# A change to a kernel

A Trainium2 kernel in raw Bass. Each change is traced through the code before it is run; then its result is given, and at the end why.

## The inputs

The reference program's inputs, by name, type and shape:

~~~text
x: float32 [6250, 256]
src: int32 [200000]
dst: int32 [200000]
edge_weight: float32 [200000]
node_vec: float32 [6250]
L0_gnn_gat_w: float32 [256, 256]
L0_gnn_gat_a_src: float32 [4, 64]
L0_gnn_gat_a_tgt: float32 [4, 64]
L0_gnn_gat_b: float32 [256]
L0_gnn_ln_local_g: float32 [256]
L0_gnn_ln_local_b: float32 [256]
L0_gnn_ln_global_g: float32 [256]
L0_gnn_ln_global_b: float32 [256]
L0_gnn_ln2_g: float32 [256]
L0_gnn_ln2_b: float32 [256]
L0_gnn_in_proj_w: float32 [512, 256]
L0_gnn_conv_w: float32 [256, 4]
L0_gnn_conv_b: float32 [256]
L0_gnn_x_proj_w: float32 [48, 256]
L0_gnn_dt_proj_w: float32 [256, 16]
L0_gnn_dt_proj_b: float32 [256]
L0_gnn_A_log: float32 [256, 16]
L0_gnn_D_param: float32 [256]
L0_gnn_out_proj_w: float32 [256, 256]
L0_gnn_wl: float32 [256, 256]
L0_gnn_wg: float32 [256, 256]
L0_gnn_ff1_w: float32 [512, 256]
L0_gnn_ff1_b: float32 [512]
L0_gnn_ff2_w: float32 [256, 512]
L0_gnn_ff2_b: float32 [256]
L0_ffn_Wg: float32 [256, 8]
L0_ffn_bg: float32 [8]
L0_ffn_W1: float32 [8, 256, 512]
L0_ffn_b1: float32 [8, 512]
L0_ffn_W2: float32 [8, 512, 256]
L0_ffn_b2: float32 [8, 256]
~~~

## The kernel

This version passes the check below. Parts that the changes do not touch are left out, as marked.

~~~python
from contextlib import ExitStack
import numpy as np
import concourse.bass as bass
from concourse import mybir
ALU = mybir.AluOpType
ACT = mybir.ActivationFunctionType
F32 = mybir.dt.float32
BF16 = mybir.dt.bfloat16
I32 = mybir.dt.int32
AX_X = mybir.AxisListType.X
RMAX = bass.bass_isa.ReduceOp.max
P = 128
N, D, E = 6250, 256, 200000
NT = -(-N // P)
# ... lines 15 to 28 left out
DC = 1564
DB = 34
NS, DR, CONV = 16, 16, 4
# ... lines 32 to 50 left out
def from_sixteen(sp, w, dram, *sems):
    for n, x in enumerate(sems):
        sp.dma_start(dram["spare"][n], w["iota"][0:16, 0:16]).then_inc(x, 16)
# ... lines 54 to 64 left out
class Steps:
    def __init__(self, eng, sem, i=0, per=0, first=1):
        self.eng, self.sem, self.i, self.per, self.n, self.first = eng, sem, i, per, 0, first
    def __call__(self, ins, wait=True):
        self.n += 1
        ins.then_inc(self.sem, 1)
        if wait:
            self.wait()
        return ins
    def wait(self):
        self.eng.wait_ge(self.sem, self.first + self.i * self.per + self.n)
    def end(self):
        assert self.n == self.per, (self.sem, self.n, self.per)
def build(nc, a, out):
    ctx = ExitStack()
    with ctx:
        def keep(name, shape, dt=F32):
            return ctx.enter_context(nc.sbuf_tensor(name, shape, dt))
        held = []
        def sem(name):
            held.append(nc.alloc_semaphore(name=name))
            return held[-1]
        def stage(run, *more):
            run(nc, sem, w, *more)
# ... lines 89 to 92 left out
        w = {
            "iota": keep("iota", [P, 512]), "part": keep("part", [P, 1]), "ident": keep("ident", [P, P]),
            "before": keep("before", [P, P]), "ones": keep("ones", [P, P]),
# ... lines 96 to 102 left out
            "sorted_x": nc.dram_tensor("sorted_x", [NP + 2 * TC, D], F32).ap(),
# ... lines 104 to 110 left out
        with nc.sbuf_tensor("XN", [P, NT, D], F32) as XN:
# ... lines 112 to 115 left out
        with nc.sbuf_tensor("ACC", [P, NT, ROW], F32) as ACC, nc.sbuf_tensor("emax", [P, NH], F32) as emax, \
                nc.sbuf_tensor("tile_score", [P, NT, 3 * NH], F32) as tile_score:
# ... lines 118 to 121 left out
def experts_of_nodes(nc, stage, w, a, dram, out):
    with nc.sbuf_tensor("W1", [P, NE, KD, HID], F32) as W1, nc.sbuf_tensor("W2", [P, NE, HT, D], F32) as W2, \
            nc.sbuf_tensor("B1", [P, NE, HID], F32) as B1, nc.sbuf_tensor("B2", [P, NE, D], F32) as B2, \
            nc.sbuf_tensor("slot_of", [P, NT, TOP], I32) as slot_of, \
            nc.sbuf_tensor("expert_of", [1, ET], I32) as expert_of:
        w.update(W1=W1, W2=W2, B1=B1, B2=B2, slot_of=slot_of, expert_of=expert_of)
# ... lines 128 to 130 left out
def constants(nc, sem, w):
    drawn, step = sem("iota_drawn"), sem("const_step")
    from_one(nc, drawn, step)
    with nc.sbuf_tensor("iota_i", [P, 512], I32) as iota_i, nc.sbuf_tensor("part_i", [P, 1], I32) as part_i, \
            nc.Block() as block:
        @block.gpsimd
        def _(pool):
            nc.gpsimd.iota(iota_i[:], pattern=[[1, 512]], base=0, channel_multiplier=0).then_inc(drawn, 1)
            nc.gpsimd.iota(part_i[:], pattern=[[1, 1]], base=0, channel_multiplier=1).then_inc(drawn, 1)
        @block.vector
        def _(dve):
            done = Steps(dve, step)
            dve.wait_ge(drawn, 1 + 2)
            done(nc.vector.tensor_copy(w["iota"][:], iota_i[:]))
            done(nc.vector.tensor_copy(w["part"][:], part_i[:]))
            done(nc.vector.memset(w["ones"][:], 1.0))
            done(nc.vector.tensor_scalar(w["ident"][:], w["iota"][:, 0:P], w["part"][:, 0:1], None, ALU.is_equal))
            done(nc.vector.tensor_scalar(w["before"][:], w["iota"][:, 0:P], w["part"][:, 0:1], None, ALU.is_lt))
def project(nc, sem, w, a, dram):
    loaded = [sem(f"x_loaded{j}") for j in range(TG)]
    w_loaded, scaled, stats, root = sem("gat_w_loaded"), sem("x_scaled"), sem("x_stats"), sem("x_root")
    turned, turned_sb, rows, rows_sb = sem("xn_turned"), sem("xn_turned_sb"), sem("proj_rows"), sem("proj_rows_sb")
    stored = [sem(f"table_stored{j}") for j in range(TG)]
    passed = sem("passed")
    wv, wv_sb, eps_set, kept = sem("score_weights"), sem("score_weights_sb"), sem("eps_set1"), sem("score_kept")
    with ExitStack() as ctx:
        sb = lambda n, s, t=F32: ctx.enter_context(nc.sbuf_tensor(n, s, t))
        ps = lambda n, s: ctx.enter_context(nc.psum_tensor(n, s, F32))
# ... lines 159 to 168 left out
        from_one(nc, scaled, stats, root, turned, turned_sb, rows, rows_sb, wv, wv_sb, eps_set, kept)
        block = ctx.enter_context(nc.Block())
        @block.sync
        def _(sp):
# ... lines 173 to 175 left out
            with sp.Fori(0, NT // TG) as i:
                for j in range(TG):
                    sp.wait_ge(scaled, 1 + i * TG)
                    sp.dma_start(X[:, j, :], x_t[bass.ds(i, 1), j, :, :].rearrange("o p d -> p (o d)")).then_inc(loaded[j], 16)
        @block.vector
        def _(dve):
# ... lines 182 to 185 left out
            with dve.Fori(0, NT // TG) as i:
                done = Steps(dve, stats, i, 2 * TG + 1)
                for j in range(TG):
                    dve.wait_ge(loaded[j], i * 16 + 16)
                    done(nc.vector.bn_stats(S6[:, j, :], X[:, j, :]), wait=False)
                for j in range(TG):
                    if j == 0:
                        done.wait()
                        apart(dve, passed)
                    done(nc.vector.bn_aggr(MV[:, j, :], S6[:, j, :]), wait=False)
# ... lines 196 to 198 left out
                for j in range(TG):
                    at = w["XN"][:, bass.ds(i * TG + j, 1), :].rearrange("p o d -> p (o d)")
                    nc.vector.tensor_scalar(at, X[:, j, :], MV[:, j, 0:1], RS[:, j:j + 1],
                                            ALU.subtract, ALU.mult)
                    dve.wait_ge(turned, 1 + i * TG)
                    nc.vector.tensor_scalar(XS[:, j, :], X[:, j, :], MV[:, j, 0:1], RS[:, j:j + 1],
                                            ALU.subtract, ALU.mult).then_inc(scaled, 1)
                for j in range(TG):
                    dve.wait_ge(rows, 1 + i * TG + j + 1)
                    dve.wait_ge(stored[j], 16 + i * 16)
                    nc.vector.tensor_copy(TR[:, j, :], pR[j % 2][:]).then_inc(rows_sb, 1)
                dve.wait_ge(rows_sb, 1 + i * TG + TG)
                nc.vector.tensor_copy(w["score"][:, bass.ds(i * TG, TG), :], TR[:, :, D:]).then_inc(kept, 1)
                dve.wait_ge(kept, 1 + i + 1)
        @block.scalar
        def _(act):
            act.wait_ge(eps_set, 1 + 1)
            with act.Fori(0, NT // TG) as i:
                act.wait_ge(stats, 1 + i * (2 * TG + 1) + 2 * TG)
                nc.scalar.activation(SD[:], MV[:, :, 1], ACT.Sqrt, bias=eps[:, 0:1]).then_inc(root, 1)
                for j in range(TG):
                    act.wait_ge(turned, 1 + i * TG + j + 1)
# ... lines 221 to 223 left out
        def _(pe):
# ... lines 225 to 231 left out
            with pe.Fori(0, NT // TG) as i:
                def turn(j):
                    pe.wait_ge(scaled, 1 + i * TG + j + 1)
                    pe.wait_ge(turned_sb, 1 + i * TG + max(j - 1, 0))
                    for k in range(KD):
                        mm = nc.tensor.transpose(pT[j % 2][:, k, :], XS[:, j, k * P:(k + 1) * P], w["ident"][:])
                    mm.then_inc(turned, 1)
                def rows_of(j):
                    pe.wait_ge(turned_sb, 1 + i * TG + j + 1)
                    pe.wait_ge(rows_sb, 1 + i * TG + max(j - 1, 0))
                    for k in range(KD):
                        mm = nc.tensor.matmul(pR[j % 2][:], XT[:, j % 2, k, :], WX[:, k, :],
                                              start=k == 0, stop=k == KD - 1)
                    mm.then_inc(rows, 1)
                for j in range(TG):
                    turn(j)
                    if j:
                        rows_of(j - 1)
                rows_of(TG - 1)
        @block.gpsimd
        def _(pool):
            from_sixteen(pool, w, dram, *stored)
            with pool.Fori(0, NT // TG) as i:
                for j in range(TG):
                    pool.wait_ge(rows_sb, 1 + i * TG + j + 1)
                    pool.dma_start(t_t[bass.ds(i, 1), j, :, :].rearrange("o p d -> p (o d)"),
                                   TR[:, j, 0:ROW]).then_inc(stored[j], 16)
            for j in range(TG):
                pool.wait_ge(stored[j], 16 + 16 * NT // TG)
def degrees(nc, sem, w, a, dram):
    loaded, split, hot, hot_used, keyed, stored = (sem(f"deg_{n}") for n in (
        "loaded", "split", "hot", "hot_used", "keyed", "stored"))
    with ExitStack() as ctx:
        sb = lambda n, s, t=F32: ctx.enter_context(nc.sbuf_tensor(n, s, t))
        src, hi_i, lo_i = sb("dg_src", [P, DC], I32), sb("dg_hi", [P, DC], I32), sb("dg_lo", [P, DC], I32)
        hi, lo, iota = sb("dg_hif", [P, DC], BF16), sb("dg_lof", [P, DC], BF16), sb("dg_iota", [P, P], BF16)
        HA, HB = sb("dg_ha", [P, 2, DB, SRC_HI], BF16), sb("dg_hb", [P, 2, DB, SRC_LO], BF16)
        noise, key = sb("dg_noise", [SRC_HI, SRC_LO]), sb("dg_key", [SRC_HI, SRC_LO])
        count = ctx.enter_context(nc.psum_tensor("dg_count", [SRC_HI, SRC_LO], F32))
        from_one(nc, split, hot, hot_used, keyed)
        block = ctx.enter_context(nc.Block())
        @block.sync
        def _(sp):
            sp.dma_start(src[:], a["src"][0:P * DC].rearrange("(p c) -> p c", p=P)).then_inc(loaded, 16)
            sp.dma_start(noise[:], a["noise"].rearrange("(r c) -> r c", c=SRC_LO)).then_inc(loaded, 16)
            sp.wait_ge(keyed, 1 + 1)
            sp.dma_start(dram["degree"].rearrange("(r c) -> r c", c=SRC_LO), key[:]).then_inc(stored, 16)
            sp.wait_ge(stored, 16)
        @block.vector
        def _(dve):
            done = Steps(dve, split)
            dve.wait_ge(loaded, 32)
            nc.vector.memset(HA[:, 0], 0.0)
            nc.vector.memset(HB[:, 0], 0.0)
            done(nc.vector.tensor_scalar(hi_i[:], src[:], 6, None, ALU.arith_shift_right), wait=False)
            done(nc.vector.tensor_scalar(lo_i[:], src[:], SRC_LO - 1, None, ALU.bitwise_and), wait=False)
            done(nc.vector.tensor_copy(iota[:], w["iota"][:, 0:P]))
            done(nc.vector.tensor_copy(hi[:], hi_i[:]), wait=False)
            done(nc.vector.tensor_copy(lo[:], lo_i[:]))
            with dve.Fori(0, DC // (2 * DB)) as i:
                for b in range(2):
                    dve.wait_ge(hot_used, 1 + (i * 2 + b + 1 if b == 0 else i * 2 + 1))
                    at = bass.ds((i * 2 + b) * DB, DB)
                    nc.vector.tensor_tensor(HA[:, b], iota[:, 0:SRC_HI].unsqueeze(1).to_broadcast([P, DB, SRC_HI]),
                                            hi[:, at].unsqueeze(2).to_broadcast([P, DB, SRC_HI]), ALU.is_equal)
                    nc.vector.tensor_tensor(HB[:, b], iota[:, 0:SRC_LO].unsqueeze(1).to_broadcast([P, DB, SRC_LO]),
                                            lo[:, at].unsqueeze(2).to_broadcast([P, DB, SRC_LO]),
                                            ALU.is_equal).then_inc(hot, 1)
            dve.wait_ge(hot_used, 1 + DC // DB + 1)
            nc.vector.tensor_tensor(key[:], count[:], noise[:], ALU.add).then_inc(keyed, 1)
        @block.tensor
        def _(pe):
            pe.wait_ge(split, 1 + 5)
            nc.tensor.matmul(count[:], HA[:, 0, 0, :], HB[:, 0, 0, :], start=True, stop=False,
                             skip_group_check=True).then_inc(hot_used, 1)
            with pe.Fori(0, DC // (2 * DB)) as i:
                for b in range(2):
                    pe.wait_ge(hot, 1 + i * 2 + b + 1)
                    for c in range(DB):
                        mm = nc.tensor.matmul(count[:], HA[:, b, c, :], HB[:, b, c, :], start=False, stop=False,
# ... lines 312 to 324 stand in the diff
        @block.sync
        def _(sp):
            sp.dma_start(KB[:], dram["degree"].partition_broadcast(P)).then_inc(loaded, 16)
            sp.dma_start(KR[:], dram["degree"].rearrange("(t p) -> t p", p=P)).then_inc(loaded, 16)
            sp.dma_start(dram["xn"].rearrange("(t p) d -> p t d", p=P), w["XN"][:]).then_inc(kept, 16)
            sp.wait_ge(blank, 1 + 2)
            sp.dma_start(dram["sorted_x"][NP:, :].rearrange("(r p) d -> p r d", p=RB), Z[:]).then_inc(kept, 16)
            sp.dma_start(dram["routed_x"].rearrange("(t p) d -> p t d", p=P), ZR[:].unsqueeze(1).to_broadcast([P, ET, D])
                         ).then_inc(kept, 16)
            sp.wait_ge(kept, 48)
        @block.tensor
# ... lines 336 to 341 stand in the diff
            nc.vector.memset(Z[:], 0.0).then_inc(blank, 1)
            nc.vector.memset(ZR[:], 0.0).then_inc(blank, 1)
            nc.vector.memset(R[:, 0, 0:1], 0.0)
# ... lines 345 to 363 stand in the diff
            pool.wait_ge(placed, 1 + 1)
            for t in range(NT):
                pool.indirect_dma_start(
                    out=dram["sorted_x"], in_=w["XN"][:, t, :], in_offset=None,
                    out_offset=bass.IndirectOffsetOnAxis(ap=w["rank"][:, t:t + 1], axis=0)).then_inc(stored, 16)
            pool.wait_ge(stored, 16 * NT)
def layers(nc, sem, w, a, dram):
    with ExitStack() as ctx:
        sb = lambda n, s, t=F32: ctx.enter_context(nc.sbuf_tensor(n, s, t))
        srcT, dstT = sb("eg_src", [P, QT * P, NJ], I32), sb("eg_dst", [P, QT * P, NJ])
        tile_of = sb("eg_tile", [1, QT * P], I32)
        pair_tables(nc, sem, w, a, srcT, dstT, tile_of)
        both_loops(nc, sem, w, a, dram, srcT, dstT, tile_of)
def pair_tables(nc, sem, w, a, srcT, dstT, tile_of):
    loaded, step, below, turned, gathered, picked, most = (sem(f"pt_{n}") for n in (
        "loaded", "step", "below", "turned", "gathered", "picked", "most"))
    copied = sem("pt_copied")
    with ExitStack() as ctx:
        sb = lambda n, s, t=F32: ctx.enter_context(nc.sbuf_tensor(n, s, t))
        ps = lambda n, s: ctx.enter_context(nc.psum_tensor(n, s, F32))
        B = NT - 1
        VI, VF, TH = sb("pt_vi", [B, ES], I32), sb("pt_vf", [B, ES]), sb("pt_th", [B, 2])
        LE, BK, AT = sb("pt_le", [B, ES]), sb("pt_bk", [B, 1]), sb("pt_at", [B, 1])
        GE = sb("pt_ge", [B, QT * P])
        KC, CC, CI = sb("pt_kc", [P, QT]), sb("pt_cc", [P, QT]), sb("pt_ci", [P, QT], I32)
        QC = sb("pt_qc", [P, QT])
        GI, GF = sb("pt_gi", [P, 2, QT, SC], I32), sb("pt_gf", [P, 2, QT, SC])
        top, top_all = sb("pt_top", [P, NH]), sb("pt_topa", [P, NH])
        pRow, pCol = ps("pt_prow", [1, QT * P]), ps("pt_pcol", [P, QT])
        pT = [ps(f"pt_pt{b}", [P, NJ, P]) for b in range(4)]
        from_one(nc, step, below, turned, picked, most, copied)
        block = ctx.enter_context(nc.Block())
        score, TSC = w["score"], w["tile_score"]
        @block.sync
        def _(sp):
            sp.dma_start(VI[:], a["last_dst"].partition_broadcast(B)).then_inc(loaded, 16)
        @block.vector
        def _(dve):
            done = Steps(dve, step)
            done(nc.vector.tensor_reduce(top[:], score[:, :, 0:NH].rearrange("p t h -> p h t"), AX_X, ALU.max))
            dve.wait_ge(loaded, 16)
            done(nc.vector.tensor_copy(VF[:], VI[:]))
            done(nc.vector.tensor_scalar(TH[:, 0:1], w["part"][0:B, 0:1], float(P), float(P), ALU.mult, ALU.add))
            done(nc.vector.tensor_scalar(LE[:], VF[:], TH[:, 0:1], 0.0, ALU.is_lt, ALU.add, accum_out=BK[:]))
            done(nc.vector.tensor_tensor(AT[:], BK[:], w["part"][0:B, 0:1], ALU.add))
            nc.vector.tensor_scalar(GE[:], w["iota"][0:B, :], AT[:, 0:1], None, ALU.is_gt).then_inc(below, 1)
            dve.wait_ge(turned, 1 + 1)
            done(nc.vector.tensor_copy(tile_of[:], pRow[:]))
            done(nc.vector.tensor_scalar(KC[:], pCol[:], -float(P), None, ALU.mult), wait=False)
            for t in range(QT):
                done(nc.vector.tensor_scalar(QC[:, t:t + 1], w["part"][:], float(t * P), None, ALU.add), wait=False)
            done.wait()
            done(nc.vector.tensor_tensor(CC[:], QC[:], pCol[:], ALU.subtract))
            nc.vector.tensor_copy(CI[:], CC[:]).then_inc(picked, 1)
            dve.wait_ge(most, 1 + 1)
            done(nc.vector.tensor_copy(TSC[:, :, 0:NH], score[:, :, NH:]), wait=False)
            done(nc.vector.tensor_tensor(TSC[:, :, 2 * NH:], score[:, :, NH:],
                                         top_all[:].unsqueeze(1).to_broadcast([P, NT, NH]), ALU.add))
            done(nc.vector.scalar_tensor_tensor(TSC[:, :, NH:2 * NH], TSC[:, :, 2 * NH:], 0.2, TSC[:, :, 2 * NH:],
                                                ALU.mult, ALU.max))
            done(nc.vector.memset(TSC[:, :, 2 * NH:], BIG))
            done(nc.vector.tensor_scalar(TSC[:, NT - 1, 2 * NH:], w["part"][:].to_broadcast([P, NH]), float(LAST), BIG,
                                         ALU.is_lt, ALU.mult))
            for t in range(QT):
                dve.wait_ge(gathered, 2 * 16 * (QT))
                done(nc.vector.tensor_copy(GF[:, 0, t, :], GI[:, 0, t, :]), wait=False)
                done(nc.vector.tensor_copy(GF[:, 1, t, :], GI[:, 1, t, :]))
                done(nc.vector.tensor_scalar(GF[:, 1, t, :], GF[:, 1, t, :], KC[:, t:t + 1], None, ALU.add))
            nc.vector.tensor_copy(TH[:, 1:2], TH[:, 0:1]).then_inc(copied, 1)
            for t in range(QT):
                for s_, dst in ((0, srcT), (1, dstT)):
                    m = 2 * t + s_
                    dve.wait_ge(turned, 1 + 2 + m)
                    nc.vector.tensor_copy(dst[:, t * P:(t + 1) * P, :].rearrange("p q j -> p j q"),
                                          pT[m % 4][:]).then_inc(copied, 1)
        @block.tensor
        def _(pe):
            pe.wait_ge(below, 1 + 1)
            nc.tensor.matmul(pRow[:], w["ones"][0:B, 0:1], GE[:], start=True, stop=True)
            for t in range(QT):
                mm = nc.tensor.matmul(pCol[:, t:t + 1], GE[:, t * P:(t + 1) * P], w["ones"][0:B, 0:1], start=True,
                                      stop=True, skip_group_check=True)
            mm.then_inc(turned, 1)
            pe.wait_ge(copied, 1 + 1)
            for m in range(2 * QT):
# ... lines 449 to 452 left out
                mm.then_inc(turned, 1)
# ... lines 454 to 463 left out
def both_loops(nc, sem, w, a, dram, srcT, dstT, tile_of):
    s = {n: sem(f"fl_{n}") for n in (
        "cleared", "index", "hot", "turned", "turned_sb", "spread", "logit", "shifted", "weight", "scaled", "summed",
# ... lines 467 to 469 left out
        "dt", "u", "BC", "dA", "dB", "h", "h0", "hc", "y", "skip", "gated", "o", "o_sb", "oT", "oT_sb", "stored")}
    gathered = [sem(f"fl_gathered{g}") for g in range(2 * GU)]
    with ExitStack() as ctx:
        sb = lambda n, s_, t=F32: ctx.enter_context(nc.sbuf_tensor(n, s_, t))
        ps = lambda n, s_: ctx.enter_context(nc.psum_tensor(n, s_, F32))
# ... lines 475 to 481 left out
        DTB, DP, A = sb("mb_dtb", [P, KD]), sb("mb_dp", [P, KD]), sb("mb_a", [P, KD, NS])
# ... lines 483 to 500 left out
        block = ctx.enter_context(nc.Block())
# ... lines 502 to 509 left out
        def _(pool):
# ... lines 511 to 513 left out
            def slot(S):
                b, q, h = S.n % (2 * GU), S.number, S.n // half
                if not early(q, 2 * GU):
                    pool.wait_ge(s["summed"], q - 2 * GU + 1)
# ... lines 518 to 536 left out
        def _(sp):
# ... lines 538 to 548 left out
            def store(c):
                sp.wait_ge(s["oT_sb"], c + 1)
                sp.dma_start(ys[bass.ds(c, 1)].rearrange("o p r d -> p (o r) d"), OR[:]).then_inc(s["stored"], 16)
# ... lines 552 to 561 left out
            sp.wait_ge(s["stored"], 16 * NC)
        @block.vector
        def _(dve):
            nc.vector.memset(ACC[:], 0.0).then_inc(s["cleared"], 1)
            nc.vector.memset(EM[:], -3e38).then_inc(s["cleared"], 1)
            for b in range(3):
                q = slice(b * 2 * NS, (b + 1) * 2 * NS)
                nc.vector.tensor_tensor(
                    SEL[q], w["part"][q, 0:1].unsqueeze(2).to_broadcast([2 * NS, 2 * NS, P]),
                    w["iota"][q, q].unsqueeze(2).to_broadcast([2 * NS, 2 * NS, P]), ALU.is_equal).then_inc(s["set"], 1)
# ... lines 572 to 574 left out
            nc.vector.tensor_scalar(A[:], AE[:], -1.0, None, ALU.mult).then_inc(s["set"], 1)
            dve.wait_ge(s["cleared"], 2)
            dve.wait_ge(s["set"], 6)
            def hot(p):
                q, n = p.number, p.n
                if not early(q, 2 * GU):
                    dve.wait_ge(s["summed"], q - 2 * GU + 1)
                nc.vector.tensor_tensor(
                    OH[:, n % (2 * GU)], w["iota"][:, 0:P].unsqueeze(1).to_broadcast([P, NJ, P]),
                    dstT[:, bass.ds(q, 1), :].rearrange("p o j -> p (o j)").unsqueeze(2).to_broadcast([P, NJ, P]),
                    ALU.is_equal).then_inc(s["hot"], 1)
            def logits(p):
# ... lines 587 to 594 left out
                nc.vector.scalar_tensor_tensor(L[:], Z[:], 0.2, Z[:], ALU.mult, ALU.max).then_inc(s["logit"], 1)
                yield
                dve.wait_ge(s["logit"], grp * 4 + 2)
                nc.vector.tensor_tensor(DM[:], L[:], pX[:, :, NH:2 * NH], ALU.subtract).then_inc(s["logit"], 1)
# ... lines 599 to 605 left out
            def scale(p):
# ... lines 607 to 610 left out
                nc.vector.tensor_tensor(rows, rows, G[g][:, at, D:].unsqueeze(3).to_broadcast([P, NJ, NH, FO]),
                                        ALU.mult).then_inc(s["scaled"], 1)
            def add(p):
# ... lines 614 to 618 left out
                dve.wait_ge(s["summed"], q + 1)
                nc.vector.tensor_tensor(at, at, pS[:], ALU.add).then_inc(s["added"], 1)
            def inflow(p):
# ... lines 622 to 625 left out
                nc.vector.tensor_tensor(dB[:, n % 2], U[:, n // NS % 2], pBC[n % 2][:, 0, :].unsqueeze(1).to_broadcast([P, KD, TC]),
                                        ALU.mult).then_inc(s["dB"], 1)
            def scan(p, k):
# ... lines 629 to 634 left out
                nc.vector.tensor_tensor_scan(H[:, n % 2, k, :], dA[:, n % 2, k, :], dB[:, n % 2, k, :],
                                             H0[:, k, n % NS:n % NS + 1], ALU.mult, ALU.add).then_inc(s["h"], 1)
            def read_out(p):
# ... lines 638 to 641 left out
                nc.vector.tensor_tensor(HC[:, n % 2], H[:, n % 2], pBC[n % 2][:, 1, :].unsqueeze(1).to_broadcast([P, KD, TC]),
                                        ALU.mult).then_inc(s["hc"], 1)
                nc.vector.tensor_copy(H0[:, :, n % NS], H[:, n % 2, :, TC - 1]).then_inc(s["h0"], 1)
            def prepare(c, b, at):
                if at == 5:
                    nc.vector.tensor_copy(XR[:, :, 0:CONV - 1], XR[:, :, TC:TC + CONV - 1]).then_inc(s["history"], 1)
                elif at in (6, 7):
                    dve.wait_ge(s["in_sb"], c + 1)
                    for t in ((0, 1) if at == 6 else (2, 3)):
                        for k in range(KD):
                            if t == 0:
                                nc.vector.tensor_scalar(CV[:, k, :], XR[:, k, 0:TC], CW[:, k, 0:1], None,
                                                        ALU.mult).then_inc(s["tap"], 1)
                                continue
                            dve.wait_ge(s["tap"], c * KD * (CONV - 1) + KD * (t - 1) + k + 1)
                            nc.vector.scalar_tensor_tensor(
                                CV[:, k, :], XR[:, k, t:t + TC], CW[:, k, t:t + 1], CV[:, k, :], ALU.mult,
                                ALU.add).then_inc(s["conv" if t == CONV - 1 else "tap"], 1)
                elif at == 10:
                    dve.wait_ge(s["bx_hi"], c + 1)
                    nc.vector.tensor_tensor(REST[:], pM[1][0:2 * NS, 0:TC], PARTS[0:2 * NS, b, :], ALU.subtract
# ... lines 663 to 665 left out
                elif at == 11:
                    dve.wait_ge(s["bx_mid"], c + 1)
                    nc.vector.tensor_tensor(PARTS[4 * NS:, b, :], REST[:], MID[:], ALU.subtract).then_inc(s["bx_lo"], 1)
                elif at in (12, 13, 14):
                    did = Steps(dve, s["series"], c, 7, first=0)
                    did.n = {12: 0, 13: 3, 14: 5}[at]
                    if at == 12:
                        dve.wait_ge(s["e"], c + 1)
                        did(nc.vector.tensor_scalar(T1[:], EX[:], 0.2, -0.25, ALU.mult, ALU.add), wait=False)
                        did(nc.vector.tensor_scalar(MASK[:], EX[:], 0.03, None, ALU.is_ge), wait=False)
                        dve.wait_ge(s["series"], c * 7 + 1)
                        did(nc.vector.tensor_tensor(T1[:], T1[:], EX[:], ALU.mult), wait=False)
                    elif at == 13:
                        did.wait()
                        did(nc.vector.scalar_tensor_tensor(T1[:], T1[:], 1.0 / 3.0, EX[:], ALU.add, ALU.mult))
                        did(nc.vector.scalar_tensor_tensor(T1[:], T1[:], -0.5, EX[:], ALU.add, ALU.mult), wait=False)
                    else:
                        did.wait()
                        did(nc.vector.scalar_tensor_tensor(T1[:], T1[:], 1.0, EX[:], ALU.add, ALU.mult))
# ... lines 685 to 691 left out
                        nc.vector.tensor_tensor(U[:, b], DT[:, b], XC[:, b], ALU.mult).then_inc(s["u"], 1)
                elif at == 15:
                    dve.wait_ge(s["u"], c + 1)
            def give_out(c, b):
# ... lines 696 to 698 left out
                for k in range(KD):
                    nc.vector.scalar_tensor_tensor(Y[:, k, :], XC[:, b, k, :], DP[:, k:k + 1], pY[:, k, :], ALU.mult,
                                                   ALU.add).then_inc(s["skip"], 1)
                dve.wait_ge(s["skip"], (c + 1) * KD)
                nc.vector.tensor_tensor(Y[:], Y[:], SZ[:, b], ALU.mult).then_inc(s["gated"], 1)
            def slot(S, last=False):
# ... lines 705 to 727 left out
                if not early(S.number, 1):
                    scale(S - 1)
# ... lines 730 to 746 left out
        def _(act):
            act.wait_ge(s["weights"], 144)
            nc.scalar.activation(AE[:], A[:], ACT.Exp).then_inc(s["rate"], 1)
            def keep_turned(p):
                q, n = p.number, p.n
                act.wait_ge(s["turned"], q + 1)
# ... lines 753 to 755 left out
            def decay(p):
# ... lines 757 to 759 left out
                for k in range(KD):
                    ins = nc.scalar.activation(dA[:, n % 2, k, :], DT[:, n // NS % 2, k, :], ACT.Exp,
                                               scale=A[:, k, n % NS:n % NS + 1])
                ins.then_inc(s["dA"], 1)
            def prepare(c, b, at):
# ... lines 765 to 786 left out
                elif at == 11:
# ... lines 788 to 794 left out
                    nc.scalar.activation(EX[:], LN[:], ACT.Exp, scale=-1.0).then_inc(s["e"], 1)
# ... lines 796 to 800 left out
            def give_out(c, at):
# ... lines 802 to 804 left out
                elif at == 5:
                    act.wait_ge(s["oT"], c + 1)
                    if not early(c, 1):
                        act.wait_ge(s["stored"], c * 16)
# ... lines 809 to 829 left out
        def _(pe):
            pe.wait_ge(s["weights"], 144)
            pe.wait_ge(s["set"], 6)
            def turn(p):
# ... lines 834 to 839 left out
                mm.then_inc(s["turned"], 1)
            def spread(p):
# ... lines 842 to 846 left out
                for j in range(NJ):
                    mm = nc.tensor.matmul(pX[:, n % GU * NJ + j, :], OHT[:, n % 2, j, :],
                                          w["tile_score"][:, bass.ds(k, 1), :].rearrange("p o c -> p (o c)"),
                                          start=True, stop=True, skip_group_check=True)
                mm.then_inc(s["spread"], 1)
            def gather_sums(p):
# ... lines 853 to 859 left out
                mm.then_inc(s["summed"], 1)
            def copies(p):
# ... lines 862 to 867 left out
                for r in range(2):
                    mm = nc.tensor.matmul(pBC[n % 2][:, r, :], SEL[:, r * NS + n % NS, :], PARTS[:, n // NS % 2, :],
                                          start=True, stop=True, skip_group_check=True)
# ... lines 871 to 884 left out
            def prepare(c, b, at):
# ... lines 886 to 910 left out
                elif at == 11:
                    pe.wait_ge(s["dt_row"], c + 1)
                    pe.wait_ge(s["z_sb"], c + 1)
                    for m in range(KD):
                        mm = nc.tensor.matmul(wide(pM[0])[:, m, :], WD[2 * NS:, m * P:(m + 1) * P], DTR[2 * NS:, :],
                                              start=True, stop=True, skip_group_check=True)
# ... lines 917 to 963 left out
def nodes(nc, sem, w, a, dram):
    s = {n: sem(f"nd_{n}") for n in (
# ... lines 966 to 968 left out
    with ExitStack() as ctx:
        sb = lambda n, s_, t=F32: ctx.enter_context(nc.sbuf_tensor(n, s_, t))
        ps = lambda n, s_: ctx.enter_context(nc.psum_tensor(n, s_, F32))
# ... lines 972 to 989 left out
        block = ctx.enter_context(nc.Block())
# ... lines 991 to 1025 left out
        def _(dve):
            did = Steps(dve, s["most"])
            did(nc.vector.memset(eps[:], EPS), wait=False)
            did(nc.vector.tensor_scalar(PRI[:], w["iota"][:, 0:NE], -1.0, float(NE), ALU.mult, ALU.add), wait=False)
            did(nc.vector.tensor_reduce(M1[:], w["emax"][:], AX_X, ALU.max), wait=False)
            dve.wait_ge(s["slack"], 1 + 1)
            nc.vector.scalar_tensor_tensor(DEN[:], SL[:], 1e-16, w["ACC"][:, :, D:], ALU.mult, ALU.add
# ... lines 1033 to 1039 left out
            with dve.Fori(0, NT // TG) as i:
# ... lines 1041 to 1045 left out
                def normalise(src, dst):
                    for j in range(TG):
                        did(nc.vector.bn_stats(S6[:, j, :], src[:, j, :]), wait=False)
                    did.wait()
# ... lines 1050 to 1056 left out
                    for j in range(TG):
                        did(nc.vector.tensor_scalar(dst[:, j, :], src[:, j, :], MV[:, j, 0:1], RS[:, j:j + 1],
                                                    ALU.subtract, ALU.mult), wait=False)
                    did.wait()
                dve.wait_ge(s["xn2_kept"], 16 + i * 16)
                heads = lambda t: t.rearrange("p j (h f) -> p j h f", h=NH)
                tt(heads(U[:]), heads(w["ACC"][:, at, 0:D]), SL[:, at, :].unsqueeze(3).to_broadcast([P, TG, NH, FO]),
                   ALU.mult)
# ... lines 1065 to 1072 left out
                tt(HL[:], HL[:], wide(vec["ln_local_g"]), ALU.mult)
# ... lines 1074 to 1077 left out
                tt(HA[:], HA[:], wide(vec["ln_global_g"]), ALU.mult)
# ... lines 1079 to 1081 left out
                tt(HL[:], HL[:], HA[:], ALU.subtract)
                dve.wait_ge(s["gate"], 1 + (i + 1) * TG)
                tt(HL[:], HL[:], U[:], ALU.mult)
# ... lines 1085 to 1092 left out
                tt(V[:], V[:], wide(vec["ln2_g"]), ALU.mult)
# ... lines 1094 to 1101 left out
                for r in range(2):
                    did(nc.vector.tensor_reduce(TP[:], SCO[:], AX_X, ALU.max))
                    tt(HIT[:], SCO[:], TP[:].unsqueeze(2).to_broadcast([P, TG, NE]), ALU.is_equal)
                    tt(HIT[:], HIT[:], wide(PRI), ALU.mult)
                    did(nc.vector.tensor_reduce(TP[:], HIT[:], AX_X, ALU.max))
                    tt(w["picks"][:, at, r, :], wide(PRI), TP[:].unsqueeze(2).to_broadcast([P, TG, NE]),
                       ALU.is_equal)
                    if r == 0:
                        did(nc.vector.scalar_tensor_tensor(SCO[:], w["picks"][:, at, r, :], -BIG, SCO[:], ALU.mult, ALU.add))
                did.end()
        @block.scalar
        def _(act):
            act.wait_ge(s["most"], 1 + 3)
            nc.scalar.activation(SL[:], w["tile_score"][:, :, NH:2 * NH], ACT.Exp, bias=M1[:, 0:1], scale=-1.0
# ... lines 1116 to 1149 left out
        def _(pe):
            pe.wait_ge(s["weights"], 16 * 15)
            with pe.Fori(0, NT // TG) as i:
# ... lines 1153 to 1170 left out
                for j in range(TG):
# ... lines 1172 to 1177 left out
                    for m in range(2 * KD):
                        for k in range(KD):
                            mm = nc.tensor.matmul(pF[j % 2][:, m, :], W1[:, k, m * P:(m + 1) * P], HT[:, j % 2, k, :],
                                                  start=k == 0, stop=k == KD - 1, skip_group_check=True)
# ... lines 1182 to 1191 left out
                for j in range(TG):
# ... lines 1193 to 1197 left out
                    for k in range(KD):
                        mm = nc.tensor.matmul(pS[:, j, :], HT[:, j % 2, k, :], WS[:, k, :], start=k == 0,
                                              stop=k == KD - 1, skip_group_check=True)
                    mm.then_inc(s["score"], 1)
def route(nc, sem, w, a, dram):
    s = {n: sem(f"rt_{n}") for n in ("weights", "counted", "step", "placed", "scattered", "passed")}
    with ExitStack() as ctx:
        sb = lambda n, s_, t=F32: ctx.enter_context(nc.sbuf_tensor(n, s_, t))
# ... lines 1206 to 1210 left out
        later = [ctx.enter_context(nc.psum_tensor(f"rt_later{b}", [P, HM, NE], F32)) for b in range(2)]
        total = [ctx.enter_context(nc.psum_tensor(f"rt_total{b}", [P, HM, NE], F32)) for b in range(2)]
        picks = w["picks"][:].rearrange("p t r e -> p (t r) e")
        from_one(nc, s["counted"], s["step"], s["placed"])
        block = ctx.enter_context(nc.Block())
# ... lines 1216 to 1225 left out
        def _(pe):
            for b in range(2):
                half = picks[:, b * HM:(b + 1) * HM, :]
                nc.tensor.matmul(later[b][:], w["before"][:], half, start=True, stop=True)
# ... lines 1230 to 1232 left out
        def _(dve):
            done = Steps(dve, s["step"])
            done(nc.vector.tensor_scalar(J[:], w["iota"][:, 0:NT], float(P), None, ALU.mult), wait=False)
# ... lines 1236 to 1238 left out
            for e in range(NE):
                done(nc.vector.tensor_tensor_scan(INC[:, :, e], w["ones"][:, 0:M], TOT[:, :, e], 0.0, ALU.mult,
                                                  ALU.add), wait=False)
            done.wait()
            done(nc.vector.tensor_tensor(GT[:], INC[:, M - 1, :].unsqueeze(2).to_broadcast([P, NE, NT]),
                                         J[:].unsqueeze(1).to_broadcast([P, NE, NT]), ALU.is_gt), wait=False)
            done(nc.vector.tensor_tensor(SL[:], INC[:], TOT[:], ALU.subtract))
            done(nc.vector.tensor_reduce(TL[:], GT[:], AX_X, ALU.add), wait=False)
# ... lines 1247 to 1249 left out
            done(nc.vector.tensor_tensor_scan(UP[:], w["ones"][:, 0:NE], TL[:], 0.0, ALU.mult, ALU.add))
            done(nc.vector.tensor_tensor(FROM[:], UP[:], TL[:], ALU.subtract))
            done(nc.vector.scalar_tensor_tensor(SL[:], FROM[:].unsqueeze(1).to_broadcast([P, M, NE]), float(P), SL[:],
                                                ALU.mult, ALU.add))
            done(nc.vector.tensor_tensor(SL[:], SL[:], picks, ALU.mult))
            done(nc.vector.tensor_reduce(SF[:], SL[:], AX_X, ALU.add))
            nc.vector.tensor_copy(w["slot_of"][:].rearrange("p t r -> p (t r)"), SF[:]).then_inc(s["placed"], 1)
            done(nc.vector.tensor_tensor(PAST[:], UP[0:1, :].unsqueeze(1).to_broadcast([1, ET, NE]),
                                         w["iota"][0:1, 0:ET].unsqueeze(2).to_broadcast([1, ET, NE]), ALU.is_le))
            done(nc.vector.tensor_reduce(EO[:], PAST[:], AX_X, ALU.add))
            done(nc.vector.tensor_scalar(EO[:], EO[:], float(NE - 1), None, ALU.min))
            done(nc.vector.tensor_copy(w["expert_of"][:], EO[:]))
        @block.gpsimd
        def _(pool):
            pool.wait_ge(s["placed"], 1 + 1)
# ... lines 1265 to 1272 left out
def experts(nc, sem, w, dram):
    s = {n: sem(f"ex_{n}") for n in ("xT", "xT_sb", "h", "h_sb", "gelu", "gT", "gT_sb", "y", "y_sb")}
    loaded, stored = [sem(f"ex_loaded{b}") for b in range(2)], [sem(f"ex_stored{b}") for b in range(2)]
    with ExitStack() as ctx:
        sb = lambda n, s_, t=F32: ctx.enter_context(nc.sbuf_tensor(n, s_, t))
        ps = lambda n, s_: [ctx.enter_context(nc.psum_tensor(f"{n}{b}", s_, F32)) for b in range(2)]
# ... lines 1279 to 1285 left out
        block = ctx.enter_context(nc.Block())
        def run(eng, step, end=ET // 2):
# ... lines 1288 to 1296 left out
        def _(sp):
            def load(t, b, i):
                if later(t, 2):
                    sp.wait_ge(s["xT"], t - 1)
                sp.dma_start(X[:, b, :], tile(xs, t)).then_inc(loaded[b], 16)
            run(sp, load)
        @block.tensor
        def _(pe):
            def turn_rows(t, b, i):
                pe.wait_ge(loaded[b], i * 16 + 16)
# ... lines 1307 to 1355 left out
        def _(dve):
# ... lines 1357 to 1363 left out
            def result(t, b, i):
                e = expert(dve, t)
                dve.wait_ge(s["y"], t + 1)
                if later(t, 2):
                    dve.wait_ge(stored[b], i * 16)
# ... lines 1369 to 1404 left out
        def _(pool):
            def store(t, b, i):
                pool.wait_ge(s["y_sb"], t + 1)
                pool.dma_start(tile(ys, t), Y[:, b, :]).then_inc(stored[b], 16)
            run(pool, store)
            for b in range(2):
                pool.wait_ge(stored[b], ET // 2 * 16)
def finish(nc, sem, w, dram, out):
    s = {n: sem(f"fi_{n}") for n in ("index", "first", "passed")}
    loaded, gathered, summed, stored = ([sem(f"fi_{n}{j}") for j in range(TG)] for n in (
        "loaded", "gathered", "summed", "stored"))
    with ExitStack() as ctx:
        sb = lambda n, s_, t=F32: ctx.enter_context(nc.sbuf_tensor(n, s_, t))
# ... lines 1418 to 1420 left out
        from_one(nc, *s.values(), *summed)
        block = ctx.enter_context(nc.Block())
        @block.sync
        def _(sp):
            from_sixteen(sp, w, dram, *stored)
            with sp.Fori(0, NT // TG) as i:
                for j in range(TG):
                    sp.wait_ge(stored[j], 16 + i * 16)
                    sp.dma_start(X[:, j, :], rows(dram["x2"], i, j)).then_inc(loaded[j], 16)
                for j in range(TG):
                    sp.wait_ge(summed[j], 1 + i + 1)
                    sp.dma_start(rows(out, i, j), X[:, j, :]).then_inc(stored[j], 16)
            for j in range(TG):
                sp.wait_ge(stored[j], 16 + NT // TG * 16)
        @block.gpsimd
        def _(pool):
            with pool.Fori(0, NT // TG) as i:
                for j in range(TG):
                    pool.wait_ge(summed[j], 1 + i)
# ... lines 1440 to 1449 left out
        def _(dve):
            with dve.Fori(0, NT // TG) as i:
                for j in range(TG):
                    dve.wait_ge(loaded[j], i * 16 + 16)
# ... lines 1454 to 1456 left out
                    nc.vector.tensor_tensor(X[:, j, :], X[:, j, :], Y[:, j, 1, :], ALU.add).then_inc(summed[j], 1)
# ... lines 1458 to 1494 left out
~~~

## The check

Each version is built for the chip and then run in the instruction-level simulator with its race detector on. The run must end, and the outputs must be finite and agree with the reference within bounds. A version can fail by a data race, a semaphore race, a deadlock, NaN or inf, wrong values, a read of memory that it has not written, or a refusal by the build. The simulator fills memory that was never written with NaN and refuses most reads of bytes that still belong to an earlier tile.

## Change 1, to the kernel above

~~~diff
--- before.py
+++ after.py
@@ -312,13 +312,15 @@
                                               skip_group_check=True)
                     mm.then_inc(hot_used, 1)
 def ranks(nc, sem, w, a, dram):
-    loaded, turned, part, placed, stored, kept, blank = (sem(f"rank_{n}") for n in (
-        "loaded", "turned", "part", "placed", "stored", "kept", "blank"))
+    loaded, turned, part, placed, stored, kept, blank, below, summed, one = (sem(f"rank_{n}") for n in (
+        "loaded", "turned", "part", "placed", "stored", "kept", "blank", "below", "summed", "one"))
     with ExitStack() as ctx:
         sb = lambda n, s, t=F32: ctx.enter_context(nc.sbuf_tensor(n, s, t))
         KB, KC, less = sb("rk_kb", [P, NP]), sb("rk_kc", [P, NT]), sb("rk_less", [P, 2, NP], BF16)
         KR, pK = sb("rk_kr", [NT, P]), ctx.enter_context(nc.psum_tensor("rk_pk", [P, NT], F32))
-        same, R, RF = sb("rk_same", [P, 4, P]), sb("rk_r", [P, NT, 3]), sb("rk_rf", [P, NT])
+        same, R, RF = sb("rk_same", [P, 2, P]), sb("rk_r", [P, NT, 3]), sb("rk_rf", [P, NT])
+        ONE, after, ALL = sb("rk_one", [P, 1], BF16), sb("rk_after", [P, P]), sb("rk_all", [P, NT])
+        pC = ctx.enter_context(nc.psum_tensor("rk_pc", [P, NT], F32))
         Z, ZR = sb("rk_blank", [RB, 2 * TS, D]), sb("rk_blank_row", [P, D])
         from_one(nc, turned, part, placed, blank)
         block = ctx.enter_context(nc.Block())
@@ -336,6 +338,13 @@
         def _(pe):
             pe.wait_ge(loaded, 32)
             nc.tensor.transpose(pK[:], KR[:], w["ident"][0:NT, 0:NT]).then_inc(turned, 1)
+            pe.wait_ge(one, 1)
+            for t in range(1, NT):
+                pe.wait_ge(below, t)
+                for u in range(t):
+                    mm = nc.tensor.matmul(pC[:, u:u + 1], less[:, t % 2, u * P:(u + 1) * P], ONE[:], start=t == u + 1,
+                                          stop=t == NT - 1, skip_group_check=True)
+                mm.then_inc(summed, 1)
         @block.vector
         def _(dve):
             done = Steps(dve, part)
@@ -345,19 +354,28 @@
             dve.wait_ge(loaded, 32)
             dve.wait_ge(turned, 1 + 1)
             done(nc.vector.tensor_copy(KC[:], pK[:]))
+            nc.vector.memset(ONE[:], 1.0).then_inc(one, 1)
+            done(nc.vector.tensor_scalar(after[:], w["before"][:], -1.0, 1.0, ALU.mult, ALU.add))
             for t in range(NT):
                 k = KC[:, t:t + 1]
                 if t:
-                    done(nc.vector.tensor_scalar(less[:, 0, 0:t * P], KB[:, 0:t * P], k, 0.0, ALU.is_le, ALU.add,
-                                                 accum_out=R[:, t, 0:1]), wait=False)
-                done(nc.vector.tensor_scalar(less[:, 1, t * P:], KB[:, t * P:], k, 0.0, ALU.is_lt, ALU.add,
-                                             accum_out=R[:, t, 1:2]), wait=False)
-                done(nc.vector.tensor_scalar(same[:, t % 4], KB[:, t * P:(t + 1) * P], k, None, ALU.is_equal))
-                done(nc.vector.tensor_tensor_reduce(out=same[:, t % 4], in0=same[:, t % 4], in1=w["before"][:], scale=1.0,
-                                                    scalar=0.0, op0=ALU.mult, op1=ALU.add,
-                                                    accum_out=R[:, t, 2:3]), wait=False)
+                    if t > 2:
+                        dve.wait_ge(summed, t - 2)
+                    nc.vector.tensor_scalar(less[:, t % 2, 0:t * P], KB[:, 0:t * P], k, 0.0, ALU.is_le, ALU.add,
+                                            accum_out=R[:, t, 0:1]).then_inc(below, 1)
+                if t:
+                    done.wait()
+                done(nc.vector.scalar_tensor_tensor(same[:, 0], KB[:, t * P:(t + 1) * P], k, w["before"][:], ALU.is_le,
+                                                    ALU.mult, accum_out=R[:, t, 1:2]), wait=False)
+                done(nc.vector.scalar_tensor_tensor(same[:, 1], KB[:, t * P:(t + 1) * P], k, after[:], ALU.is_lt,
+                                                    ALU.mult, accum_out=R[:, t, 2:3]), wait=False)
             done.wait()
+            dve.wait_ge(below, NT - 1)
             done(nc.vector.tensor_reduce(RF[:], R[:], AX_X, ALU.add))
+            done(nc.vector.tensor_scalar(ALL[:], w["iota"][:, 0:NT], -float(P), float(P * (NT - 1)), ALU.mult, ALU.add))
+            done(nc.vector.tensor_tensor(RF[:], RF[:], ALL[:], ALU.add))
+            dve.wait_ge(summed, NT - 1)
+            done(nc.vector.tensor_tensor(RF[:, 0:NT - 1], RF[:, 0:NT - 1], pC[:, 0:NT - 1], ALU.subtract))
             nc.vector.tensor_copy(w["rank"][:], RF[:]).then_inc(placed, 1)
         @block.gpsimd
         def _(pool):
~~~

### Trace

1. The hunks in order.
 - Semaphores `below`, `summed`, `one` are added; `from_one` still lists only `turned, part, placed, blank`.
 - `same` shrinks from 4 to 2 planes. `ONE` (bf16 [P,1]), `after` [P,P], `ALL` [P,NT] and PSUM `pC` [P,NT] fp32 are new.
 - PE gains a loop of t from 1 to NT-1 and u from 0 to t-1, with matmuls from `less[:, t % 2, ...]` into `pC[:, u:u+1]`.
 - DVE sets `ONE` and `after`. The compares with later tiles go, `less` becomes a two-plane ring over t, and two `scalar_tensor_tensor` fill `R[:, t, 1]` and `R[:, t, 2]`.
 - The tail adds `ALL` to `RF`, subtracts `pC`, and then casts to `rank`.

2. Arithmetic as intended. NT = ceil(6250/128) = 49. For node n in tile u the old rank counted keys <= k in earlier tiles, keys < k in later tiles, and ties before it inside the tile. The new one takes later tiles as 128*(48-u) minus the number of later nodes m with key_n <= key_m. `less` for tile t holds exactly `KB[n] <= k_m`, and contracting over partitions with `ONE` counts the m. `ALL` is -128u + 6144 = 128*(48-u), so u=48 gives 0 and needs no `pC` column. Within the tile, `before` with `is_le` plus `after` with `is_lt` covers every other node, and self fails `is_lt`. The formula is right if `pC[:, u]` really sums t = u+1..48.

3. Are the new counts satisfiable? `one`, `below` and `summed` are outside `from_one`, and their waits use zero-based values. `one` reaches 1 by the memset. `below` rises once per t>=1, so `pe.wait_ge(below, t)` sees t at t=1, 24 and 48. `summed` rises once per t. DVE at t=3 waits for 1, at t=24 for 22, at t=48 for 46. PE at t=46 needs `below` 46, which DVE issued earlier. No cycle forms; the final `summed` wait is 48 and PE supplies 48.

4. Is the ring safe? t=3 rewrites plane 1, last read by PE at t=1, and `summed >= 1` follows t=1's last matmul. The Trainium skill's TensorE page states that MATMULs complete in program order, so the increment on the last `mm` covers all u. t=2 uses plane 0 for the first time. PE reads columns 0 to t*128-1, exactly those written for that t. Closed by `dve.wait_ge(summed, t - 2)`.

5. Are `same`, `after` and `R` ordered? `after` is written under a waiting `done`, before t=0 reads it. For t>=1 `done.wait()` precedes the rewrite of both `same` planes. `R[:, t, 0]` is covered by `dve.wait_ge(below, NT - 1)` with 48 increments; `R[:, t, 1:3]` by the last `done.wait()`. `R[:, 0, 0]` keeps its memset, which precedes waited work on the FIFO vector queue. All three columns are written before the reduction.

6. Operands: the stationary `less` slice is [128,128] bf16, the moving `ONE` is [128,1] bf16, and the output is [128,1] fp32 in PSUM. That is legal in shape and memory. The vector subtract has one PSUM input and one SBUF input. The `scalar_tensor_tensor` inputs all start at partition 0. How `accum_out` folds on that instruction is not stated by the Trainium skill, so that point stays open without a finding. SBUF changes by a few hundred bytes downward: `same` loses 1024, while `after` adds 512 and `ALL` 196.

7. Could `pK` and `pC` collide in a bank? DVE copies `pK` under a waiting `done` before the memset that raises `one`, and PE waits `one` before its first `pC` write. DVE reads `pC` only after `summed` 48. Even in one bank no two engines overlap.

8. Does `pC` accumulate? The line is `start=t == u + 1, stop=t == NT - 1`, with `skip_group_check=True`. `pC` has 49 fp32 columns, 196 bytes, and every output covers all 128 partitions. The groups of different u stay open across the outer t loop, so their accumulations interleave. The Trainium skill's PSUM page says that a first matmul clears the written bits of the whole 2 KiB bank in the written quadrants, and that a later one without the flag overwrites where the bit is clear.
 - t=1: u=0 starts; column 0 holds c(1,0) and its bit is set.
 - t=2: u=0 adds, giving c(1,0)+c(2,0). u=1 then starts, clears column 0's bit and sets column 1's.
 - t=3: u=0 finds its bit clear and overwrites with c(3,0), losing t=1 and t=2. u=1 adds. u=2 starts and clears both bits.
 - t=24: u=0..22 were cleared by the start of u=22 at t=23 and none was set again, save column 22 itself. So u=0..21 overwrite, u=22 adds, and u=23 starts and clears.
 - t=48: u=0..45 overwrite, u=46 adds to its t=47 value, and u=47 starts.
 At the end columns 0..45 hold only c(48,u). Columns 46 and 47 are right. This is the page's case of two groups open in one bank × quadrant, and the loop order makes it certain.

9. Correction to the scope of step 2: its formula fails for u=0..45, with `pC` too small and ranks too large. For u=0, `R` contributes 0..127, `ALL` 6144 and `pC` at most 128, so tile 0 lands near the top instead of spreading over 0..6271.

10. Where does that go? Is it out of bounds? The maximum is 128u + 127 + 128*(48-u) = 6271, and `sorted_x` has NP + 2*TC rows with NP = 6272 on this tiling, so no address is outside. But the ranks are no longer a permutation. Tile 0 alone puts 128 nodes into a narrow band, many nodes share rows, and as many rows of `sorted_x[0:NP]` receive nothing. The printed initialisation fills only `sorted_x[NP:, :]` with `Z`. The holes keep the simulator's NaN.

11. Duplicate rows also mean that several of the 49 `indirect_dma_start` calls write the same DRAM row with no wait between them. That is a possible race report; whether data-dependent rows are seen by the detector is not settled by the printed lines.

12. The reading of `sorted_x` in the later stage is left out, but the name says that stage consumes sorted rows, and its `tensor_tensor_scan` carries state through `H0` from chunk to chunk. A NaN row that this stage reads is enough for the failure.

13. Ranking: the bank-wide clear in step 8 is certain on every schedule. Its first visible form is most likely NaN from unwritten sorted rows; a race on duplicated rows, or finite wrong values, come after it in likelihood. Synchronisation and shapes otherwise close. The forecast is a failure by NaN.

Verdict before the run: it produces NaN or inf (chance of passing: 4 in 100).

### Result

The version failed with a data race.

~~~text
RaceCondition: Single-core race (core 0)
WRITE(sorted_x) without proper synchronization with prior op WRITE(sorted_x) that updates rank_stored to 16, but this WRITE only waited on rank_stored >= 0 since its last clear or decrement (114 increments before that are not counted). Both are SDMA packets (numbered per (queue, engine) ring, over the whole run, in the order their producers registered them): prior is packet #56 on SWDGE queue 0 (qPoolDynamic) engine 13; current is packet #57 on SWDGE queue 0 (qPoolDynamic) engine 1: different SDMA engines of one queue, and nothing but a waited semaphore orders packets across engines. Remedy: w [cut]
Prior Instruction I-2351 :  PL DMACopy out=[dt.float32@sorted_x_set:[[256, 6720], [1, 256]]] in=[dt.float32@XN_set:[[12544, 128], [1, 256]], dt.int32@rank_set:[[49, 128], [1, 1]], R[Pool_last_index_2349]] queue=qPoolDynamic mode=Copy oob_is_err=True cce_op=AluOpType.bypass single_packet=False ant_dge_precooked=False  update:S[rank_stored]+=16
Current Instruction I-2354 :  PL DMACopy out=[dt.float32@sorted_x_set:[[256, 6720], [1, 256]]] in=[dt.float32@XN_set+256:[[12544, 128], [1, 256]], dt.int32@rank_set+1:[[49, 128], [1, 1]], R[Pool_last_index_2352]] queue=qPoolDynamic mode=Copy oob_is_err=True cce_op=AluOpType.bypass single_packet=False ant_dge_precooked=False  update:S[rank_stored]+=16
~~~

## Trying a fix

Step 8 found the fault, and step 11 its symptom: I-2351 and I-2354 scatter `XN` tiles 0 and 1 through colliding `rank` values into `sorted_x`, unordered between engines 13 and 1. The remedy text is cut. One bank-clearing start, at t=1, u=0, must serve every column.

~~~diff
--- before.py
+++ after.py
@@ -343,5 +343,5 @@
                 pe.wait_ge(below, t)
                 for u in range(t):
-                    mm = nc.tensor.matmul(pC[:, u:u + 1], less[:, t % 2, u * P:(u + 1) * P], ONE[:], start=t == u + 1,
+                    mm = nc.tensor.matmul(pC[:, u:u + 1], less[:, t % 2, u * P:(u + 1) * P], ONE[:], start=t == 1,
                                           stop=t == NT - 1, skip_group_check=True)
                 mm.then_inc(summed, 1)
~~~

At t=1 only u=0 exists, so exactly one matmul clears the bank. Each later column finds its bit clear, overwrites once and then adds, so ranks become a permutation and the scatter rows are distinct. No count or space changes. The remaining risk is that `accum_out` of `scalar_tensor_tensor` does not fold by addition, or that the simulator objects to a column whose first matmul has no start; both look unlikely. Chance of passing: 88 in 100.

The patched version passed the check.

The pass confirms that one start, at t=1 and u=0, leaves the later columns able to sum, and that `accum_out` folds as the ranks need. The patched version was not run on a chip. It cures the fault, adds no wait and gives up no part of the change. "must serve every column" claims too much: a `pC` zeroed by the vector engine, with no start at all, is another cure on trn2.

## Why change 1 failed

By the Trainium skill's PSUM page, of groups that are open at once in one bank and quadrant only the first matmul issued there may carry the start; the other groups, in disjoint columns, find their bits clear and overwrite. `start=t == u + 1` gave each of the 48 groups a start.

Before the change the scatter loop, with one wait after its 49 DMAs, was protected by distinct rows alone.

A chip would be harmed: the PSUM page gives wrong sums without an error, and the DMA page says nothing orders DMAs across engines.

The trace in hindsight. Step 8's recount holds; step 13 ranked the symptoms wrongly. Step 2 described the old rank inexactly: `less[:, 1, t * P:]` also counted the smaller keys of the node's own tile, not only those of later tiles; nothing later rests on that. Step 13 put NaN first, although a NaN needs a later stage to read a hole, while the duplicate writes meet inside `ranks`, at the second scatter.

Step 11 had the race in hand and left it as "not settled by the printed lines". The printed code, with the report, settles it: the passing kernel has the same loop, `indirect_dma_start(... out=dram["sorted_x"] ...)` for every t with `pool.wait_ge(stored, 16 * NT)` only afterwards. A detector that checks these writes, as the report shows, but ignored the row values would have refused that kernel, so it must judge the actual rows, and ranks repeated between two of these scatters must show as a race.

The NaN of steps 10 and 12 never showed, since the run stopped at the race; in the patched version the ranks fill the rows, so neither the holes nor the duplicates remain. Its pass also closes the `accum_out` point that step 6 left open.

To carry over. When a change interleaves accumulation groups of several columns in one PSUM bank, check which start clears whose bits. When the sums become scatter indices, ask first whether unordered writes now share a row, before looking for a later read of the holes.
